# A change to a kernel

A Trainium2 kernel in raw Bass. Each change is traced through the code before it is run; then its result is given, and at the end why.

## The inputs

From the reference program:

~~~python
kernel_name = 'mk_conv_seq_d2_conv_nchw96_r4_490bd8'
~~~

The reference program's inputs, by name, type and shape:

~~~text
x: float32 [4, 24, 64, 64]
L0_conv_rpb_table: float32 [225, 3]
L0_conv_qkv_w: float32 [72, 24]
L0_conv_qkv_b: float32 [72]
L0_conv_proj_w: float32 [24, 24]
L0_conv_proj_b: float32 [24]
L0_conv_norm1_g: float32 [24]
L0_conv_norm1_b: float32 [24]
L0_conv_norm2_g: float32 [24]
L0_conv_norm2_b: float32 [24]
L0_conv_pin_w: float32 [126, 24]
L0_conv_dw_w: float32 [126, 1, 3, 3]
L0_conv_pout_w: float32 [24, 63]
L1_conv_w1: float32 [24, 24]
L1_conv_b1: float32 [24]
L1_conv_g1: float32 [24]
L1_conv_be1: float32 [24]
L1_conv_m1: float32 [24]
L1_conv_v1: float32 [24]
L1_conv_wg: float32 [48, 48]
L1_conv_bg: float32 [48]
L1_conv_gg: float32 [48]
L1_conv_beg: float32 [48]
L1_conv_mg: float32 [48]
L1_conv_vg: float32 [48]
L1_conv_w2: float32 [24, 48]
L1_conv_b2: float32 [24]
L1_conv_g2: float32 [24]
L1_conv_be2: float32 [24]
L1_conv_m2: float32 [24]
L1_conv_v2: float32 [24]
L1_conv_wf1: float32 [96, 24]
L1_conv_bf1: float32 [96]
L1_conv_wf2: float32 [24, 96]
L1_conv_bf2: float32 [24]
~~~

## The kernel

This version passes the check below. Parts that the changes do not touch are left out, as marked.

~~~python
from contextlib import ExitStack
import concourse.bass as bass
from concourse import mybir
F32 = mybir.dt.float32
F32R = mybir.dt.float32r
ALU = mybir.AluOpType
ACT = mybir.ActivationFunctionType
AX = mybir.AxisListType
B, C, H, W = 4, 24, 64, 64
NT = H * W
WS, SHIFT = 8, 4
NH, HD = 3, 8
HID = 63
BC = B * C
G2 = 2 * C
F4 = 4 * C
CH = 512
NCH = NT // CH
WT = WS * WS
NREG = 4
KX = BC + 1 + NREG
TOK = CH // 128
# ... lines 23 to 44 left out
(X_B1, X_G1, X_BE1, X_M1, X_V1, X_B2, X_G2, X_BE2, X_M2, X_V2, X_BF2, X_BNEPS) = range(12)
PAD = 128
VW = 2 * HD + 2
RING = 4
def build(nc, xw, xt, feat, pack, out):
    scratch = nc.dram_tensor("scratch", [B, PAD + C * NT + PAD], F32, kind="Internal").ap()
    with ExitStack() as ctx:
        def sb(stack, name, shape, dt=F32):
            return stack.enter_context(nc.sbuf_tensor(name, shape, dt))
        def sem(name):
            return ctx.enter_context(nc.semaphore(name))
        psum = ctx.enter_context(nc.psum_tensor("psum", [128, 8 * 512], F32))
        def bank(n, cols=512):
            return psum[:, 512 * n:512 * n + cols]
# ... lines 59 to 76 left out
        x1s = sb(until_y, "x1s", [BC, 2, 8, W])
# ... lines 78 to 80 left out
        def wt(name, c0=0, c1=None):
            r, c = PACK[name]
            a = PACK_AT[name]
            return pk[0:r, a + c0:a + (c if c1 is None else c1)]
        def vec(n):
            return wt("vecs", n, n + 1)
        def vec_x(n):
            return wt("vecs_x", n, n + 1)
        wca, wcb = wt("pina"), wt("pinb")
# ... lines 90 to 101 left out
        gel = sb(late, "gel", [64, 4, CH])
        sta2 = sb(late, "sta2", [RS, NT])
        stb2 = sb(late, "stb2", [RS, NT])
        gated = sb(late, "gated", [128, NT])
        gf = sb(late, "gf", [F4, 2, B, CH])
# ... lines 107 to 109 left out
        xj = sb(graph, "xj", [128, 4, CH])
        gg = sb(graph, "gg", [128, 2, 2, CH])
        near = sb(graph, "near", [128, 2, 8, W])
        yo = sb(graph, "yo", [128, 2, CH])
# ... lines 114 to 118 left out
        def stack(n, b):
            return ((sta[0:RS, 0, :], stb[0:RS, 0, :]), (sta[0:RS, 1, :], stb[0:RS, 1, :]),
                    (sta2[:, :], stb2[:, :]), (sta[0:RS, 0, :], stb[0:RS, 0, :]))[b][n]
        stacked = [sta[:, 1, :], stb[:, 1, :]]
        x_in = [sem(f"x_in{n}") for n in range(RING)]
        channels_in = [sem(f"channels_in{n}") for n in range(RING)]
        rows_in, first_in, rpb_in, weights_in = (sem(n) for n in ("rows_in", "first_in", "rpb_in", "weights_in"))
        queries_zeroed, values_zeroed, value_ones, consts_ready, filled = (
            sem(n) for n in ("queries_zeroed", "values_zeroed", "value_ones", "consts_ready", "filled"))
        rpb_ready = sem("rpb_ready")
        positions_ready, one_ready = sem("positions_ready"), sem("one_ready")
        first_k_made, first_q_made, first_keys, first_queries = (
            sem(n) for n in ("first_k_made", "first_q_made", "first_keys", "first_queries"))
        roots_ready, folding, folded = sem("roots_ready"), sem("folding"), sem("folded")
        shift_made, shift_ready = sem("shift_made"), sem("shift_ready")
        sum_ready, mean_ready, cen_ready, sqr_ready, ssq_ready, var_ready, rstd_ready, xhat_ready, xs_turned, \
            xs_ready = (sem(n) for n in ("sum_ready", "mean_ready", "cen_ready", "sqr_ready", "ssq_ready", "var_ready",
                                         "rstd_ready", "xhat_ready", "xs_turned", "xs_ready"))
        x1_turned, sum2_ready, cen2_ready, sqr2_ready, ssq2_ready, var2_ready, rstd2_ready = (
            sem(n) for n in ("x1_turned", "sum2_ready", "cen2_ready", "sqr2_ready", "ssq2_ready", "var2_ready",
                             "rstd2_ready"))
        root_ready = sem("root_ready")
        gained_ready, norm2_ready, y_ready = sem("gained_ready"), sem("norm2_ready"), sem("y_ready")
        y_stored = [sem(f"y_stored{par}") for par in range(2)]
        x1_stored = [sem(f"x1_stored{par}") for par in range(2)]
        q_made, k_made, stq_ready, kmv_ready = (sem(n) for n in ("q_made", "k_made", "stq_ready", "kmv_ready"))
        v_made, val_ready = sem("v_made"), sem("val_ready")
        scores_made, max_ready, diff_ready, turned, probs_ready, mixed = (
            sem(n) for n in ("scores_made", "max_ready", "diff_ready", "turned", "probs_ready", "mixed"))
        rz_ready, ot_ready, out_turned, mt_ready, projected, x1s_ready = (
            sem(n) for n in ("rz_ready", "ot_ready", "out_turned", "mt_ready", "projected", "x1s_ready"))
        bordered, edged = ([sem(f"{name}{n}") for n in range(2)] for name in ("bordered", "edged"))
        pads_in, stack_in = sem("pads_in"), [[sem(f"stack_in{n}{b}") for b in range(B)] for n in range(2)]
        conv_made, gelu_ready, gated_ready = sem("conv_made"), sem("gelu_ready"), sem("gated_ready")
        pout_made, x2_ready, w1_made, h_ready = sem("pout_made"), sem("x2_ready"), sem("w1_made"), sem("h_ready")
        h_doubled = sem("h_doubled")
        gg_ready, gf_ready, x1_zeroed = sem("gg_ready"), sem("gf_ready"), sem("x1_zeroed")
        hpart_ready, hmin_ready = sem("hpart_ready"), sem("hmin_ready")
        rows_ready = sem("rows_ready")
        hcopied, hall_ready = sem("hcopied"), sem("hall_ready")
# ... lines 159 to 165 stand in the diff
        R1, RG, R2, ONE, SPARE = 9, 10, 11, 12, 13
        def col(n, rows=128):
            return small[0:rows, n:n + 1]
        def wait(eng, s, count):
            if isinstance(count, int) and count <= 0:
                return
            eng.wait_ge(s, count)
        def chunk(buf, n):
            return buf[:, bass.ts(n, CH)]
        def own_rows(p):
            return slice(64 * p, 64 * p + 64)
        def other_rows(p):
            return slice(64 * (1 - p), 64 * (1 - p) + 64)
        def identity_of(p, par):
            rows = other_rows(p)
            dst = stq[rows, par, p].rearrange("k w (j q) -> k (w j) q", q=WT)
            return dst, wt("eye", rows.start, rows.stop)[rows].unsqueeze(1).to_broadcast([64, 2 * WS, WT])
        def positions_of(p, par):
            rows = other_rows(p)
            dst = kmv[rows, par, p].rearrange("k w h n -> k w (h n)")
            return dst, wt("rpb")[rows].unsqueeze(1).to_broadcast([64, WS, NH * WT])
        def keys_of(p, h, par, at=7, w0=0, w1=WS):
            rows = own_rows(p)
            return (kmv[rows, par, p, w0:w1, h, :],
                    bank(at, WT * (w1 - w0))[rows].rearrange("k (w n) -> k w n", n=WT), wt("scales", h, h + 1)[rows])
        def queries_of(r, par, at=6, w0=0, w1=WS):
            p, j = divmod(r, 2)
            rows = slice(32 * r, 32 * r + 32)
            return (stq[rows, par, p, w0:w1, WT * j:WT * j + WT],
                    bank(at, WT * (w1 - w0))[rows].rearrange("k (w n) -> k w n", n=WT), wt("scales", 3, 4)[rows])
        FIRST_K, FIRST_Q = (7, 4), (6, 3)
        def y_count(par, b):
            return 16 * (1 if par else 3) * (b + 1)
        def x1_count(par, b):
            return 16 * 5 * (b + 1)
        def store_y(queue, m):
            b, i = divmod(m, 2)
            queue.wait_ge(y_ready, m + 1)
            tokens = scratch[b, PAD:PAD + C * NT].rearrange("(t c) -> t c", c=C)
            def rows_of(row, groups):
                part = tokens[W * row:W * (row + 8 * groups)]
                return part.rearrange("(g p k) c -> p g (k c)", g=groups, k=TOK)
# ... lines 208 to 210 left out
            if i:
                queue.dma_start(rows_of(32 - SHIFT, 4), ytok[:, 1]).then_inc(done, 16)
            else:
                queue.dma_start(rows_of(8 - SHIFT, 3), ytok[:, 0, 1:4]).then_inc(done, 16)
                queue.dma_start(half_of(H - SHIFT), ytok[0:64, 0, 0]).then_inc(done, 16)
                queue.dma_start(half_of(0), ytok[64:128, 0, 0]).then_inc(done, 16)
        def load_stack(queue, b, n):
            c0, c1 = STACKS[n]
            for y in range(3):
                src = scratch[b]
                off = PAD + (y - 1) * W - 1 + c0 * NT
                src = bass.AP(src.tensor, src.offset + off, [[NT, c1 - c0], [1, 3], [1, NT]])
                queue.dma_start(stack(n, b)[y:RS:3], src).then_inc(stack_in[n][b], 16)
        out_rows = out.rearrange("b c h w -> (b c) (h w)")
        def x_of(c):
            return x1[:, c // 4, 8 * (c % 4):8 * (c % 4) + 8].rearrange("p r w -> p (r w)")
        def result_of(c, j, h):
            b, n = 2 * (c // 4) + j, 4 * h + c % 4
            rows = 64 * h + 32 * j
            return out_rows[C * b:C * b + C, n * CH:(n + 1) * CH], yo[rows:rows + C, c % 2, :]
        def store_last(queue, n):
            c = NCH - 1
            queue.wait_ge(yo_ready, NCH)
            for h in range(2):
# ... lines 235 to 242 stand in the diff
        block = ctx.enter_context(nc.Block())
        @block.sync
        def _(sp):
            p0, p1, p2, p3 = PACK_LOADS
            def load_tokens(m):
                if m >= RING:
                    sp.wait_ge(cen_ready, m - RING + 1)
                sp.dma_start(xtok[:, m % RING], xt[:, GR * C * m:GR * C * (m + 1)]).then_inc(x_in[m % RING], 16)
            def load_channels(m):
                if m >= RING:
                    sp.wait_ge(x1s_ready, m - RING + 1)
                sp.dma_start(xin[:, m % RING], chunk(xw, m)).then_inc(channels_in[m % RING], 16)
            def store_x1(m):
                b, i = divmod(m, 2)
                sp.wait_ge(x1s_ready, m + 1)
                if m == 0:
                    sp.wait_ge(x1_zeroed, 1)
                pair, j = divmod(b, 2)
                for g in range(4):
                    src = x1s[C * g:C * g + C, i]
                    def half(h):
                        return x1[64 * h + 32 * j:64 * h + 32 * j + C, pair]
                    if g == 0:
                        sp.dma_start(half(1 - i)[:, H // 2 - SHIFT:H // 2], src[:, 0:SHIFT]).then_inc(x1_stored[i], 16)
                        sp.dma_start(half(i)[:, 0:8 - SHIFT], src[:, SHIFT:8]).then_inc(x1_stored[i], 16)
                    else:
                        sp.dma_start(half(i)[:, 8 * g - SHIFT:8 * g + 8 - SHIFT], src).then_inc(x1_stored[i], 16)
            def wait_for_y(b):
                for par in range(2):
                    sp.wait_ge(y_stored[par], y_count(par, b))
            load_tokens(0)
            sp.dma_start(pk[:, p0:p1], pack[:, p0:p1]).then_inc(first_in, 16)
            sp.dma_start(xs[BC:KX, :, :], feat.rearrange("k (i n) -> k i n", i=2)).then_inc(rows_in, 16)
            sp.dma_start(pk[:, p1:p2], pack[:, p1:p2]).then_inc(rpb_in, 16)
            load_tokens(1)
            load_tokens(2)
            sp.dma_start(pk[:, p2:p3], pack[:, p2:p3]).then_inc(weights_in, 16)
# ... lines 280 to 282 left out
            sp.dma_start(bass.AP(scratch.tensor, 0, [[2 * PAD + C * NT, B], [PAD + C * NT, 2], [1, PAD]]),
                         feat[1:2, 0:2 * B * PAD].rearrange("o (b e n) -> (o b) e n", b=B, e=2))\
                .then_inc(pads_in, 16)
            for m in range(NCH):
                if m + RING < NCH:
                    load_tokens(m + RING)
                if m >= 3:
                    store_y(sp, m - 3)
# ... lines 291 to 294 left out
                if m in (4, 6):
                    if m == 4:
                        sp.wait_ge(pads_in, 16)
                    b = m // 2 - 2
                    wait_for_y(b)
                    load_stack(sp, b, 0)
                    load_stack(sp, b, 1)
            store_y(sp, 5)
            wait_for_y(2)
            sp.wait_ge(scores_made, WS * NCH)
            load_stack(sp, 2, 0)
            load_stack(sp, 2, 1)
            store_x1(6)
            store_x1(7)
            wait_for_y(3)
# ... lines 310 to 322 stand in the diff
                sp.wait_ge(last_stored[par], 16 * B // 2)
        @block.gpsimd
        def _(pool):
            g = nc.gpsimd
            g.memset(col(ONE, 128), 1.0).then_inc(one_ready, 1)
# ... lines 328 to 345 left out
            def centre(m):
                pool.wait_ge(sum_ready, m + 1)
                g.tensor_scalar(mean[:, :], sums[:, 0, :], 1.0 / C, None, ALU.mult).then_inc(mean_ready, 1)
# ... lines 349 to 351 left out
            def first_norm(m):
# ... lines 353 to 357 left out
                g.tensor_tensor(xhat[:, :, :].rearrange("p k (r c) -> p (k r) c", c=C), cen[:, m % 2],
                                rstd[:, 0, :].unsqueeze(2).to_broadcast([128, GR, C]), ALU.mult).then_inc(xhat_ready, 1)
            def second_norm(m):
                b, par = divmod(m, 2)
                pool.wait_ge(cen2_ready, m + 1)
                g.tensor_tensor(gained[:, :, :], cen2[:, par],
                                wt("gain2").unsqueeze(1).to_broadcast([128, GR, C]), ALU.mult)\
# ... lines 365 to 370 left out
                g.tensor_tensor(cen2[:, par], gained[:, :, :],
                                rstd[:, 1, :].unsqueeze(2).to_broadcast([128, GR, C]), ALU.mult).then_inc(norm2_ready, 1)
                pool.wait_ge(norm2_ready, m + 1)
                if b:
                    pool.wait_ge(y_stored[par], y_count(par, b - 1))
                g.tensor_tensor(ytok[:, par].rearrange("p g (k c) -> p k g c", c=C),
                                cen2[:, par].rearrange("p (k g) c -> p k g c", g=4),
                                wt("shift2").unsqueeze(1).unsqueeze(1).to_broadcast([128, TOK, 4, C]), ALU.add)\
                    .then_inc(y_ready, 1)
            def edges(b):
                for n in range(2):
                    image = stack(n, b).rearrange("k (h w) -> k h w", w=W)
                    pool.wait_ge(stack_in[n][b], 48)
                    def mask(part, side):
                        return g.tensor_scalar(part, part, wt("edge", side, side + 1), None, ALU.mult)
# ... lines 386 to 409 left out
                    second_norm(m - 2)
                if m == 6:
                    edges(0)
            edges(1)
            second_norm(6)
# ... lines 415 to 421 stand in the diff
                        pool.dma_start(*result_of(c, j, h)).then_inc(stored[c % 2], 16)
        @block.tensor
        def _(pe):
            mm = nc.tensor.matmul
            def first_qk():
                pe.wait_ge(xs_ready, 1)
                pe.wait_ge(rows_in, 16)
                for half in range(2):
                    part = slice(256 * half, 256 * half + 256)
                    mm(bank(FIRST_K[half], 256), wt("wk"), xs[:, 0, part], start=True, stop=True)                        .then_inc(first_k_made, 1)
                    mm(bank(FIRST_Q[half], 256), wt("wq"), xs[:, 0, part], start=True, stop=True)                        .then_inc(first_q_made, 1)
            def make_q(m):
                pe.wait_ge(xs_ready, m + 1)
                mm(bank(6), wt("wq"), xs[:, m % 2, :], start=True, stop=True).then_inc(q_made, 1)
            def make_k(m):
                wait(pe, x1s_ready, m - 2)
                mm(bank(7), wt("wk"), xs[:, m % 2, :], start=True, stop=True).then_inc(k_made, 1)
            def make_v(m, at=6):
                wait(pe, stq_ready, m)
                for t in range(TOK):
                    l = mm(bank(at)[:, BC * t:BC * t + BC], xs[:, m % 2, 128 * t:128 * t + 128], wt("wv"),
                           start=True, stop=True)
                l.then_inc(v_made, 1)
            def turn_xhat(m, at=6):
                pe.wait_ge(xhat_ready, m + 1)
                for k in range(TOK):
                    l = nc.tensor.transpose(bank(at)[0:BC, 128 * k:128 * k + 128], xhat[:, k, :], wt("eye"))
                l.then_inc(xs_turned, 1)
            def turn_x1(m):
                pe.wait_ge(x1s_ready, m + 1)
                rows = x1s[:, m % 2].rearrange("b r w -> b (r w)").rearrange("b (p k) -> b k p", k=TOK)
                for k in range(TOK):
                    l = nc.tensor.transpose(bank(6)[:, BC * k:BC * k + BC], rows[:, k, :],
                                            wt("eye", 0, BC)[0:BC])
                l.then_inc(x1_turned, 1)
            def scores(m, pair):
# ... lines 458 to 467 left out
                wait(pe, diff_ready, t)
                for w in range(2):
                    s = bank(w, 2 * NH * WT)
                    for p in range(2):
                        l = mm(s[:, NH * WT * p:NH * WT * (p + 1)], stq[:, m % 2, p, 2 * pair + w, :],
                               kmv[:, m % 2, p, 2 * pair + w].rearrange("k h n -> k (h n)"), start=True, stop=True)
                    l.then_inc(scores_made, 1)
            def turn(t):
                pe.wait_ge(diff_ready, t + 1)
                wait(pe, probs_ready, t)
                for k in range(2 * NH):
                    l = nc.tensor.transpose(psum[:, 1024 + 128 * k:1024 + 128 * k + 128],
                                            diff[:, t % 2, k].rearrange("p w n -> p (w n)"), wt("eye"))
                l.then_inc(turned, 1)
            def mix(m, l):
                t, half = 4 * m + l, l // 2
                if l == 0:
                    pe.wait_ge(val_ready, m + 1)
                if l % 2 == 0:
                    wait(pe, ot_ready, 2 * m + half - 1)
                pe.wait_ge(probs_ready, t + 1)
                o = bank(4 + half)
                for k in range(2 * NH):
                    p, h = divmod(k, NH)
                    at = VW * (6 * (l % 2) + k)
                    for j in range(2):
                        part = slice(128 * k + WT * j, 128 * k + WT * j + WT)
                        x = mm(o[WT * j:WT * j + WT, at:at + VW], pt[:, t % 2, part], val[:, m % 2, l, p, j, h, :],
                               start=True, stop=True)
                x.then_inc(mixed, 1)
            def turn_out(m):
                pe.wait_ge(ot_ready, 2 * m + 2)
                for k in range(TOK):
                    l = nc.tensor.transpose(bank(7)[0:BC, 128 * k:128 * k + 128], ot[:, m % 2, BC * k:BC * k + BC],
                                            wt("eye"))
                l.then_inc(out_turned, 1)
            def project(m):
# ... lines 505 to 507 left out
                mm(bank(7)[0:BC], wt("wproj"), mt[:, :], start=True, stop=True).then_inc(projected, 1)
# ... lines 509 to 560 left out
            make_q(1)
            for m in range(NCH):
                attend(m)
            def convolve(u):
                b, c = place_of(u)
# ... lines 566 to 624 stand in the diff
            turn_out(7)
            convolve(1)
            project(7)
            convolve(2)
            pe.wait_ge(cen2_ready, NCH - 1)
            turn_x1(7)
            for u in range(3, B * NCH):
# ... lines 632 to 634 left out
                if u == 16:
                    mm(bank(7)[0:F4, 0:1], wt("wf1")[0:C], col(T2, C), start=True, stop=True).then_inc(shift_made, 1)
# ... lines 637 to 639 left out
                    first_product(OUT_AT[u - 1])
                if u == GRAPH_AT:
                    grapher_in_first(0)
                if 0 <= u - GRAPH_AT - 1 < 4:
                    c = u - GRAPH_AT - 1
# ... lines 645 to 666 stand in the diff
            a = nc.scalar.activation
            def square(k, m):
                centred, consumed, done = ((cen_ready, ssq_ready, sqr_ready), (cen2_ready, ssq2_ready, sqr2_ready))[k]
                act.wait_ge(centred, m + 1)
                wait(act, consumed, m)
                a(sqr[:, k], (cen2 if k else cen)[:, m % 2], ACT.Square).then_inc(done, 1)
            def take_xs(m, at=6):
                act.wait_ge(xs_turned, m + 1)
                wait(act, v_made, m - 1)
                a(xs[0:BC, m % 2, :], bank(at)[0:BC], ACT.Identity, bias=vec(V_N1B), scale=vec(V_N1G))\
                    .then_inc(xs_ready, 1)
            def take_q(m):
                act.wait_ge(q_made, m)
                wait(act, scores_made, WS * (m - 1))
                if m < 2:
                    act.wait_ge(queries_zeroed, m + 1)
                for r in range(4):
                    dst, src, own = queries_of(r, m % 2)
                    l = a(dst, src, ACT.Copy, scale=own)
                l.then_inc(stq_ready, 1)
            def take_first_q():
                act.wait_ge(queries_zeroed, 1)
                for half in range(2):
                    act.wait_ge(first_q_made, half + 1)
                    for r in range(4):
                        dst, src, own = queries_of(r, 0, FIRST_Q[half], 4 * half, 4 * half + 4)
                        l = a(dst, src, ACT.Copy, scale=own)
                    l.then_inc(first_queries, 1)
            def take_k(m, p):
                act.wait_ge(k_made, m)
                wait(act, scores_made, WS * (m - 1))
                for h in range(NH):
                    dst, src, own = keys_of(p, h, m % 2)
                    l = a(dst, src, ACT.Copy, scale=own)
                if p:
                    l.then_inc(kmv_ready, 1)
            def take_v(m, at=6):
                act.wait_ge(v_made, m + 1)
                wait(act, mixed, 4 * (m - 1))
                if m < 2:
                    act.wait_ge(value_ones, 1)
                for w in range(2):
                    rows = slice(64 * w, 64 * w + 64)
                    dst = val[rows, m % 2].rearrange("k t p j h c -> k (t p j h) c")[:, :, HD * w:HD * w + HD]
                    l = a(dst, bank(at)[rows, 0:TOK * BC].rearrange("k (x d) -> k x d", d=HD), ACT.Copy)
                l.then_inc(val_ready, 1)
            def take_out(m):
                act.wait_ge(out_turned, m + 1)
                wait(act, projected, m)
                if m == 0:
                    act.wait_ge(filled, 1)
                a(mt[0:BC, :], bank(7)[0:BC], ACT.Copy).then_inc(mt_ready, 1)
            def exps(t):
                act.wait_ge(turned, t + 1)
                wait(act, mixed, t - 1)
                a(pt[:, t % 2, :], psum[:, 1024:1024 + 768], ACT.Exp).then_inc(probs_ready, 1)
# ... lines 723 to 743 left out
            a(col(SPARE, 128), col(ONE, 128), ACT.Sqrt)
# ... lines 745 to 748 left out
            a(col(R1), vec_x(X_V1), ACT.Sqrt, bias=vec_x(X_BNEPS))
            a(col(R2), vec_x(X_V2), ACT.Sqrt, bias=vec_x(X_BNEPS))
            a(col(RG), wt("vecs_g", 4, 5), ACT.Sqrt, bias=vec_x(X_BNEPS)).then_inc(roots_ready, 1)
            a(col(SPARE + 1, 128), col(ONE, 128), ACT.Exp)
# ... lines 753 to 760 left out
            take_xs(1, 4)
            exps(0)
            take_q(1)
            square(0, 2)
            for m in range(NCH):
# ... lines 766 to 789 stand in the diff
            gelu_c(0)
            take_out(7)
            gelu_c(1)
            for u in range(2, B * NCH):
                gelu_c(u)
# ... lines 795 to 797 left out
                    store_y(act, 6)
                if u == 7:
                    store_y(act, 7)
                if u - 1 in OUT_AT:
                    for part in range(2):
# ... lines 803 to 817 stand in the diff
            v = nc.vector
            def add_up(k, m):
                if k == 0:
                    dve.wait_ge(x_in[m % RING], 16 * (m // RING + 1))
                    wait(dve, cen_ready, min(m, 2))
                    wait(dve, mean_ready, m - 2)
                    src, done = xtok[:, m % RING].rearrange("p (g c) -> p g c", c=C), sum_ready
                else:
                    dve.wait_ge(x1_turned, m + 1)
                    wait(dve, cen2_ready, m)
                    src, done = bank(6)[:, 0:TOK * BC].rearrange("p (g c) -> p g c", c=C), sum2_ready
                v.tensor_reduce(sums[:, k, :], src, AX.X, ALU.add).then_inc(done, 1)
                return src
            def centre(k, m):
                src = add_up(k, m)
                summed, done, dst = ((sum_ready, cen_ready, cen), (sum2_ready, cen2_ready, cen2))[k]
                if k:
                    wait(dve, y_ready, m - 1)
                dve.wait_ge(summed, m + 1)
                v.scalar_tensor_tensor(dst[:, m % 2], sums[:, k, :].unsqueeze(2).to_broadcast([128, GR, C]), -1.0 / C,
                                       src, ALU.mult, ALU.add).then_inc(done, 1)
            def variance(k, m):
# ... lines 840 to 842 left out
                v.tensor_reduce(squares[:, k, :], sqr[:, k], AX.X, ALU.add).then_inc(summed, 1)
                dve.wait_ge(summed, m + 1)
                wait(dve, rooted, m)
                v.tensor_scalar(var[:, k, :], squares[:, k, :], 1.0 / C, LN_EPS, ALU.mult, ALU.add).then_inc(done, 1)
            def first_normalise():
# ... lines 848 to 850 left out
                v.tensor_tensor(xhat[:, :, :].rearrange("p k (r c) -> p (k r) c", c=C), cen[:, 0],
                                rstd[:, 0, :].unsqueeze(2).to_broadcast([128, GR, C]), ALU.mult)\
                    .then_inc(xhat_ready, 1)
            def subtract_max(t):
                slot = t % 2
                wait(dve, turned, t - 1)
                for w in range(2):
                    groups = bank(w, 2 * NH * WT).rearrange("p (g n) -> p g n", n=WT)
# ... lines 859 to 864 left out
            def divide(m, half):
                g = 2 * m + half
                dve.wait_ge(mixed, 2 * g + 2)
                o = bank(4 + half, 12 * VW).rearrange("p (n c) -> p n c", c=VW)
                v.reciprocal(rz[:, half], o[:, :, 2 * HD:VW]).then_inc(rz_ready, 1)
                dve.wait_ge(rz_ready, g + 1)
                wait(dve, out_turned, m - 1)
                v.tensor_tensor(ot[:, m % 2, 2 * BC * half:2 * BC * (half + 1)]
                                .rearrange("p (n w d) -> p n w d", w=2, d=HD),
                                o[:, :, 0:2 * HD].rearrange("p n (w d) -> p n w d", d=HD),
                                rz[:, half].unsqueeze(3).to_broadcast([128, 12, 2, HD]), ALU.mult).then_inc(ot_ready, 1)
            def residual(m):
                b, par = divmod(m, 2)
                dve.wait_ge(projected, m + 1)
                dve.wait_ge(channels_in[m % RING], 16 * (m // RING + 1))
                if b:
                    dve.wait_ge(x1_stored[par], x1_count(par, b - 1))
                    dve.wait_ge(x1_turned, m - 1)
                src = bank(7)[0:BC].rearrange("p (w r s) -> p w r s", r=WS, s=WS)
                add = xin[:, m % RING].rearrange("p (w r s) -> p w r s", r=WS, s=WS)
                dst = x1s[:, par]
                cut = WS - SHIFT
                v.tensor_tensor(dst[:, :, SHIFT:W - cut].rearrange("p r (w s) -> p w r s", s=WS),
                                src[:, 0:WS - 1], add[:, 0:WS - 1], ALU.add)
# ... lines 889 to 919 left out
            def take_first_k(half):
                dve.wait_ge(first_k_made, half + 1)
                for p in range(2):
                    for h in range(NH):
                        dst, src, own = keys_of(p, h, 0, FIRST_K[half], 4 * half, 4 * half + 4)
                        l = v.tensor_scalar(dst, src, own, None, ALU.mult)
# ... lines 926 to 944 left out
            norms = ((S1, R1, vec_x(X_G1), vec_x(X_B1), vec_x(X_M1), vec_x(X_BE1), T1),
                     (S2, R2, vec_x(X_G2), vec_x(X_B2), vec_x(X_M2), vec_x(X_BE2), T2),
                     (SG, RG, wt("vecs_g", 1, 2), wt("vecs_g", 0, 1), wt("vecs_g", 3, 4), wt("vecs_g", 2, 3), TG))
            for s, r, gain, b0, average, beta, t in norms:
                v.tensor_tensor(col(s), col(r), gain, ALU.mult)
                l = v.tensor_tensor(col(t), b0, average, ALU.subtract)
            l.then_inc(folding, 1)
            dve.wait_ge(folding, 2)
            for s, r, gain, b0, average, beta, t in norms:
                l = v.scalar_tensor_tensor(col(t), col(t), col(s), beta, ALU.mult, ALU.add)
            v.tensor_tensor(wca, wca, wt("dwa"), ALU.mult)
            v.tensor_tensor(wcb, wcb, wt("dwb"), ALU.mult).then_inc(folded, 1)
            for m in range(1, NCH):
                attend(m)
            def gate(u):
                b, c = place_of(u)
                dve.wait_ge(gelu_ready, u + 1)
# ... lines 962 to 968 stand in the diff
                    .then_inc(rows_ready, 1)
            def parity_minima(n):
                first = n % 4 == 0
                dve.wait_ge(h_ready, n + 1)
                if n == 0:
                    for par in range(2):
                        dve.wait_ge(y_stored[par], y_count(par, B - 1))
                if n == 4:
                    dve.wait_ge(hall_ready, 1)
                here = chunk(stacked[0], n)
                part = hmin if first else hpart[:, n % 2]
                v.tensor_reduce(part[:, :, :], here.rearrange("p (r q w) -> p q w r", q=2, w=W), AX.X, ALU.min)\
                    .then_inc(hpart_ready, 1)
                if n < NCH - 2:
                    row_minima(n)
# ... lines 984 to 987 left out
            def join_halves(pair):
                wait(dve, near_ready, 8 * pair)
                for h in range(2):
                    l = v.tensor_copy(hall[own_rows(h)], hmin[own_rows(1 - h)])
                l.then_inc(hcopied, 1)
                dve.wait_ge(hcopied, pair + 1)
                v.tensor_tensor(hall[:, :, :], hall[:, :, :], hmin[:, :, :], ALU.min).then_inc(hall_ready, 1)
                dve.wait_ge(hall_ready, pair + 1)
            def nearest(c):
                par = c % 2
# ... lines 998 to 1004 stand in the diff
                for q in range(2):
                    wm = wmin[:, 8 * c:8 * c + 8, :].rearrange("p (r q) x -> p q r x", q=2)[:, q]
                    v.tensor_tensor(near[:, par].rearrange("p (r q) (w x) -> p q r w x", q=2, x=2)[:, q],
                                    hall[:, q, :].rearrange("p (w x) -> p w x", x=2).unsqueeze(1)
                                    .to_broadcast([128, 4, W // 2, 2]),
                                    wm.unsqueeze(2).to_broadcast([128, 4, W // 2, 2]), ALU.min)\
                        .then_inc(near_ready, 1)
                dve.wait_ge(near_ready, 2 * (c + 1))
                v.tensor_tensor(xj[:, c % 4, :], chunk(stacked[0], c), near[:, par].rearrange("p r w -> p (r w)"),
# ... lines 1014 to 1031 stand in the diff
            gate(0)
            residual(7)
            gate(1)
            gate(2)
            centre(1, 7)
            gate(3)
            variance(1, 7)
            for u in range(4, B * NCH):
                gate(u)
                if u == 17:
                    dve.wait_ge(shift_made, 1)
                    v.tensor_tensor(col(BF, F4), bank(7)[0:F4, 0:1], wt("bf1"), ALU.add).then_inc(shift_ready, 1)
                if u in OUT_AT:
                    second_residual(OUT_AT[u])
                if u - 2 in OUT_AT:
                    parity_minima(OUT_AT[u - 2])
# ... lines 1048 to 1075 stand in the diff
    import numpy as np
    f = np.float32
    def stack_rows():
        return [(slice(3 * z + y, RS, 9), y, z) for y in range(3) for z in range(3)]
    x = np.roll(a["x"], (WS - SHIFT, -SHIFT), axis=(2, 3))
    x = x.reshape(B, C, 2, 2, 2, WS, 4, 2, WS).transpose(0, 2, 3, 4, 6, 7, 1, 5, 8)
# ... lines 1082 to 1093 left out
    for b in range(B):
        rows = slice(C * b, C * b + C)
        p["wq"][rows, 32 * b:32 * b + C] = qkv_w[0:C].T
        p["wk"][rows, 32 * b:32 * b + C] = qkv_w[C:2 * C].T
        p["wv"][rows, rows] = qkv_w[2 * C:].T
        p["wq"][BC, 32 * b:32 * b + C] = qkv_b[0:C]
        p["wk"][BC, 32 * b:32 * b + C] = qkv_b[C:2 * C]
        p["wv"][BC, rows] = qkv_b[2 * C:]
# ... lines 1102 to 1111 left out
        for h in range(NH):
            at = 2 * HD * (NH * pair + h) + HD * j
            p["wproj"][at:at + HD, rows] = a["L0_conv_proj_w"][:, HD * h:HD * h + HD].T
        p["wproj"][BC, rows] = a["L0_conv_proj_b"]
        wide = slice(32 * b, 32 * b + C)
        p["pout"][64 * j:64 * j + HID, 32 * j:32 * j + C] = a["L0_conv_pout_w"].T
        wg = a["L1_conv_wg"].T
        cols = slice(64 * j, 64 * j + G2)
        own, other = slice(32 * b, 32 * b + C), slice(32 * (b ^ 1), 32 * (b ^ 1) + C)
        p["wgh"][own, cols], p["wgx"][own, cols] = wg[0:C], wg[C:]
        p["wg"][own, cols], p["wg"][other, cols] = wg[0:C], wg[C:]
        p["w1"][wide, wide] = a["L1_conv_w1"].T
        p["w2"][cols, 32 * j:32 * j + C] = a["L1_conv_w2"].T
        for n, name in enumerate(["bg", "gg", "beg", "mg", "vg"]):
            p["vecs_g"][cols, n] = a["L1_conv_" + name]
        p["wf1"][wide] = a["L1_conv_wf1"].T
# ... lines 1128 to 1134 left out
    for n, name in enumerate(["norm1_g", "norm1_b"]):
        p["vecs"][:, n] = np.tile(a["L0_conv_" + name], B)
# ... lines 1137 to 1139 left out
    for part in range(2):
        outs, src = slice(64 * part, 64 * part + HID), slice(HID * part, HID * part + HID)
        for n, (weights, taps_of) in enumerate((("pina", "dwa"), ("pinb", "dwb"))):
            for rows, y, z in stack_rows():
                p[weights][rows, outs] = pin[src, slice(*STACKS[n])].T
                p[taps_of][rows, outs] = taps[None, src, 3 * y + z]
    p["wf2"][:, 0:C] = a["L1_conv_wf2"].T
    for rows, y, z in stack_rows():
# ... lines 1148 to 1162 left out
~~~

## The check

Each version is built for the chip and then run in the instruction-level simulator with its race detector on. The run must end, and the outputs must be finite and agree with the reference within bounds. A version can fail by a data race, a semaphore race, a deadlock, NaN or inf, wrong values, a read of memory that it has not written, or a refusal by the build. The simulator fills memory that was never written with NaN and refuses most reads of bytes that still belong to an earlier tile.

## Change 1, to the kernel above

~~~diff
--- before.py
+++ after.py
@@ -159,7 +159,7 @@
         near_ready, xj_ready, wg_made = sem("near_ready"), sem("xj_ready"), sem("wg_made")
         w2_made, x3_ready, wf1_made, wf2_made, yo_ready = (
             sem(n) for n in ("w2_made", "x3_ready", "wf1_made", "wf2_made", "yo_ready"))
-        xj_in = [sem(f"xj_in{n}") for n in range(4)]
+        xj_in = [[sem(f"xj_in{n}{a}") for a in range(2)] for n in range(4)]
         stored = [sem(f"stored{par}") for par in range(2)]
         last_stored = [sem(f"last_stored{n}") for n in range(2)]
         S1, T1, S2, T2, SG, TG, BF = 0, 1, 2, 3, 4, 5, 6
@@ -235,8 +235,29 @@
                 queue.dma_start(*result_of(c, n, h)).then_inc(last_stored[n], 16)
         OUT_AT = {16 * (n // 4) + 10 + 2 * (n % 4): n for n in range(NCH - 1)}
         GRAPH_AT = 21
+        LATE = 26
+        def conv_bank(u):
+            return u % 4 if u < LATE else u % 2
+        def bank_free(u):
+            return u - 3 if u < LATE else u - 1
+        def out_bank(n):
+            return 4 if n < 4 else 2
+        def first_bank(n):
+            return 5 if n < 4 else 3
+        def graph_bank(c):
+            return 6 if c < 4 else 0
+        def w2_bank(c):
+            return 4 if c < 4 else 2
+        def result_bank(c):
+            return 4 if c < 2 else 3
         def gates_before_out(n):
             return 16 * (n // 4) + 10 + 2 * (n % 4)
+        def place_xj(queue, c, a):
+            queue.wait_ge(xj_ready, c + 1)
+            for d in range(2):
+                own, other = 64 * a + 32 * d, 64 * a + 32 * (1 - d)
+                queue.dma_start(chunk(stacked[d], c)[other:other + C], xj[own:own + C, c % 4, :])\
+                    .then_inc(xj_in[c % 4][a], 16)
         def place_of(u):
             b, k = divmod(u, NCH)
             return b, 4 * (k % 2) + k // 2
@@ -310,13 +331,8 @@
             sp.wait_ge(conv_made, NCH)
             load_stack(sp, 3, 0)
             load_stack(sp, 3, 1)
-            def place_xj(c):
-                sp.wait_ge(xj_ready, c + 1)
-                for b in range(B):
-                    src, dst = xj[32 * b:32 * b + C, c % 4, :], chunk(stacked[b % 2], c)[32 * (b ^ 1):32 * (b ^ 1) + C]
-                    sp.dma_start(dst, src).then_inc(xj_in[c % 4], 16)
             for c in (1, 2, 3, 5, 6, 7):
-                place_xj(c)
+                place_xj(sp, c, 0)
             store_last(sp, 0)
             for par in range(2):
                 sp.wait_ge(stored[par], 16 * B * (NCH // 2 - par))
@@ -415,7 +431,12 @@
             second_norm(7)
             edges(2)
             edges(3)
+            for c in (1, 2, 3):
+                place_xj(pool, c, 1)
             for c in range(NCH - 1):
+                if c == 2:
+                    for n in (5, 6, 7):
+                        place_xj(pool, n, 1)
                 pool.wait_ge(yo_ready, c + 1)
                 for j in range(2):
                     for h in range(2):
@@ -566,59 +587,64 @@
                 if u % NCH == 0:
                     pe.wait_ge(edged[0], b + 1)
                     pe.wait_ge(edged[1], b + 1)
-                wait(pe, gated_ready, u - 3)
-                mm(bank(u % 4), wca, chunk(stack(0, b), c), start=True, stop=False)
-                mm(bank(u % 4), wcb, chunk(stack(1, b), c), start=False, stop=True).then_inc(conv_made, 1)
+                wait(pe, gated_ready, bank_free(u))
+                mm(bank(conv_bank(u)), wca, chunk(stack(0, b), c), start=True, stop=False)
+                mm(bank(conv_bank(u)), wcb, chunk(stack(1, b), c), start=False, stop=True).then_inc(conv_made, 1)
             def gated_out(n):
                 pe.wait_ge(gated_ready, gates_before_out(n))
-                wait(pe, h_doubled, n)
+                wait(pe, x2_ready, n)
                 for h in range(2):
-                    l = mm(bank(4)[own_rows(h)], wt("pout"), chunk(gated, 4 * h + n % 4), start=True, stop=True)
+                    l = mm(bank(out_bank(n))[own_rows(h)], wt("pout"), chunk(gated, 4 * h + n % 4), start=True, stop=True)
                 l.then_inc(pout_made, 1)
             def first_product(n):
                 pe.wait_ge(x2_ready, n + 1)
-                mm(bank(4), wt("w1"), x_of(n), start=True, stop=True).then_inc(w1_made, 1)
+                wait(pe, h_doubled, n)
+                mm(bank(first_bank(n)), wt("w1"), x_of(n), start=True, stop=True).then_inc(w1_made, 1)
             def grapher_in_first(c):
+                pe.wait_ge(shift_ready, 1)
                 wait(pe, gg_ready, c)
                 for a in range(2):
-                    mm(bank(5 + a), wt("wgh")[own_rows(a)], chunk(stacked[0], c)[own_rows(a)], start=True, stop=False)
+                    mm(bank(graph_bank(c) + a), wt("wgh")[own_rows(a)], chunk(stacked[0], c)[own_rows(a)], start=True, stop=False)
                 pe.wait_ge(xj_ready, c + 1)
                 for a in range(2):
-                    l = mm(bank(5 + a), wt("wgx")[own_rows(a)], xj[own_rows(a), c % 4, :], start=False, stop=True)
+                    l = mm(bank(graph_bank(c) + a), wt("wgx")[own_rows(a)], xj[own_rows(a), c % 4, :], start=False, stop=True)
                 l.then_inc(wg_made, 1)
             def grapher_in(c):
-                pe.wait_ge(xj_in[c % 4], 64 * (c // 4 + 1))
+                for a in range(2):
+                    pe.wait_ge(xj_in[c % 4][a], 32 * (c // 4 + 1))
                 wait(pe, gg_ready, c)
                 for d in range(2):
                     for a in range(2):
-                        l = mm(bank(5 + a)[own_rows(d)], wt("wg", 64 * d, 64 * d + 64)[own_rows(a)],
+                        l = mm(bank(graph_bank(c) + a)[own_rows(d)], wt("wg", 64 * d, 64 * d + 64)[own_rows(a)],
                                chunk(stacked[d], c)[own_rows(a)], start=True, stop=True)
                 l.then_inc(wg_made, 1)
             def grapher_out(c):
-                if c == 0:
-                    pe.wait_ge(shift_ready, 1)
                 wait(pe, x3_ready, c)
                 pe.wait_ge(gg_ready, c + 1)
                 for a in range(2):
-                    l = mm(bank(7)[own_rows(a)], wt("w2"), gg[:, c % 2, a, :], start=True, stop=True)
+                    l = mm(bank(w2_bank(c))[own_rows(a)], wt("w2"), gg[:, c % 2, a, :], start=True, stop=True)
                 l.then_inc(w2_made, 1)
             def mlp_in(c):
                 pe.wait_ge(x3_ready, c + 1)
                 if c == 0:
-                    pe.wait_ge(gated_ready, B * NCH)
+                    pe.wait_ge(gg_ready, 4)
+                    pe.wait_ge(x3_ready, 4)
                 wait(pe, gf_ready, 2 * c)
+                if c <= 2:
+                    wait(pe, yo_ready, c)
                 for b in range(B):
                     rows = slice(32 * b, 32 * b + 32)
-                    l = mm(bank(b)[0:F4], wt("wf1")[rows], x_of(c)[rows], start=True, stop=True)
+                    l = mm(bank(4 + b)[0:F4], wt("wf1")[rows], x_of(c)[rows], start=True, stop=True)
                 l.then_inc(wf1_made, 1)
             def mlp_out(c):
-                if c == 0:
+                if c == 2:
                     pe.wait_ge(h_doubled, NCH)
                 wait(pe, yo_ready, c)
                 for b in range(B):
                     if b % 2 == 0:
-                        pe.wait_ge(gf_ready, 2 * c + b // 2 + 1)
-                    l = mm(bank(4)[32 * b:32 * b + 32], wt("wf2"), gf[:, c % 2, b, :], start=True, stop=True)
+                        pe.wait_ge(gf_ready, 2 * (c + 1) if c < 2 else 2 * c + b // 2 + 1)
+                    l = mm(bank(result_bank(c))[32 * b:32 * b + 32], wt("wf2"), gf[:, c % 2, b, :],
+                           start=True, stop=True)
                 l.then_inc(wf2_made, 1)
             pe.wait_ge(folded, 1)
             convolve(0)
@@ -645,22 +671,26 @@
                     grapher_out(c)
                     if c < 3:
                         grapher_in(c + 1)
+                if u == LATE:
+                    mlp_in(0)
+                if u == LATE + 2:
+                    mlp_out(0)
+                if u == LATE + 3:
+                    mlp_in(1)
+                if u == LATE + 5:
+                    mlp_out(1)
             gated_out(7)
-            mlp_in(0)
+            mlp_in(2)
             first_product(7)
-            mlp_in(1)
-            mlp_out(0)
+            mlp_out(2)
+            mlp_in(3)
             grapher_in_first(4)
-            mlp_out(1)
-            mlp_in(2)
             for c in range(4, NCH):
                 grapher_out(c)
                 if c + 1 < NCH:
                     grapher_in(c + 1)
-                mlp_out(c - 2)
-                mlp_in(c - 1)
-            mlp_out(6)
-            mlp_in(7)
+                mlp_out(c - 1)
+                mlp_in(c)
             mlp_out(7)
         @block.scalar
         def _(act):
@@ -766,24 +796,24 @@
                 attend(m)
             def normed(n, part):
                 act.wait_ge(w1_made, n + 1)
-                a(chunk(stacked[part], n), bank(4), ACT.Identity, bias=col(T1), scale=col(S1))\
+                a(chunk(stacked[part], n), bank(first_bank(n)), ACT.Identity, bias=col(T1), scale=col(S1))\
                     .then_inc((h_ready, h_doubled)[part], 1)
             def gelu_c(u):
                 act.wait_ge(conv_made, u + 1)
                 wait(act, gated_ready, u - 3)
-                a(gel[:, u % 4, :], bank(u % 4)[0:64], ACT.Gelu).then_inc(gelu_ready, 1)
+                a(gel[:, u % 4, :], bank(conv_bank(u))[0:64], ACT.Gelu).then_inc(gelu_ready, 1)
             def gelu_g(c):
                 wait(act, w2_made, c - 1)
                 act.wait_ge(wg_made, c + 1)
-                a(gg[:, c % 2], psum[:, 5 * 512:7 * 512].rearrange("p (a n) -> p a n", a=2), ACT.Gelu, bias=col(TG),
-                  scale=col(SG)).then_inc(gg_ready, 1)
+                a(gg[:, c % 2], psum[:, 512 * graph_bank(c):512 * graph_bank(c) + 1024].rearrange("p (a n) -> p a n", a=2),
+                  ACT.Gelu, bias=col(TG), scale=col(SG)).then_inc(gg_ready, 1)
             def gelu_f(c, half):
                 if c == 0 and half == 0:
                     act.wait_ge(shift_ready, 1)
                 act.wait_ge(wf1_made, c + 1)
                 wait(act, wf2_made, c - 1)
                 a(gf[:, c % 2, 2 * half:2 * half + 2, :],
-                  psum[0:F4, 1024 * half:1024 * half + 1024].rearrange("p (b n) -> p b n", b=2),
+                  psum[0:F4, 2048 + 1024 * half:2048 + 1024 * half + 1024].rearrange("p (b n) -> p b n", b=2),
                   ACT.Gelu, bias=col(BF, F4)).then_inc(gf_ready, 1)
             act.wait_ge(folded, 1)
             square(1, 6)
@@ -803,15 +833,22 @@
                         normed(OUT_AT[u - 1], part)
                 if 0 <= u - GRAPH_AT < 4:
                     gelu_g(u - GRAPH_AT)
-            gelu_f(0, 0)
+                if u in (LATE, LATE + 1):
+                    gelu_f(0, u - LATE)
+                if u in (LATE + 3, LATE + 4):
+                    gelu_f(1, u - LATE - 3)
+            gelu_f(2, 0)
             normed(7, 0)
-            gelu_f(0, 1)
+            gelu_f(2, 1)
             normed(7, 1)
-            for c in range(1, NCH):
+            gelu_f(3, 0)
+            gelu_f(3, 1)
+            gelu_g(4)
+            for c in range(4, NCH):
+                if c + 1 < NCH:
+                    gelu_g(c + 1)
                 gelu_f(c, 0)
                 gelu_f(c, 1)
-                if c + 3 < NCH:
-                    gelu_g(c + 3)
             store_last(act, 1)
         @block.vector
         def _(dve):
@@ -962,7 +999,7 @@
                 if b >= 2:
                     dve.wait_ge(pout_made, c % 4 + 1)
                 v.tensor_tensor(gated[64 * (b % 2):64 * (b % 2) + 64, c * CH:(c + 1) * CH],
-                                bank(u % 4)[64:128], gel[:, u % 4, :], ALU.mult).then_inc(gated_ready, 1)
+                                bank(conv_bank(u))[64:128], gel[:, u % 4, :], ALU.mult).then_inc(gated_ready, 1)
             def row_minima(n):
                 v.tensor_reduce(wmin[:, 8 * n:8 * n + 8, :],
                                 chunk(stacked[0], n).rearrange("p (r x q) -> p r q x", q=2, x=W // 2), AX.X, ALU.min)\
@@ -998,7 +1035,8 @@
                 if c == 4:
                     dve.wait_ge(wg_made, 1)
                 elif c > 4:
-                    dve.wait_ge(xj_in[c % 4], 64)
+                    for a in range(2):
+                        dve.wait_ge(xj_in[c % 4][a], 32)
                 if c >= 6:
                     dve.wait_ge(rows_ready, c + 1)
                 wait(dve, xj_ready, c - 1)
@@ -1014,18 +1052,18 @@
                                 ALU.subtract).then_inc(xj_ready, 1)
             def second_residual(n):
                 dve.wait_ge(pout_made, n + 1)
-                if n == 0:
+                if n % 4 == 0:
                     for par in range(2):
-                        dve.wait_ge(x1_stored[par], x1_count(par, B - 1))
-                v.tensor_tensor(x_of(n), bank(4), x_of(n), ALU.add).then_inc(x2_ready, 1)
+                        dve.wait_ge(x1_stored[par], x1_count(par, 2 * (n // 4) + 1))
+                v.tensor_tensor(x_of(n), bank(out_bank(n)), x_of(n), ALU.add).then_inc(x2_ready, 1)
             def add_shortcut(c):
                 dve.wait_ge(w2_made, c + 1)
                 dve.wait_ge(w1_made, c + 1)
-                v.scalar_tensor_tensor(x_of(c), bank(7), col(S2), x_of(c), ALU.mult, ALU.add).then_inc(x3_ready, 1)
+                v.scalar_tensor_tensor(x_of(c), bank(w2_bank(c)), col(S2), x_of(c), ALU.mult, ALU.add).then_inc(x3_ready, 1)
             def finish(c):
                 dve.wait_ge(wf2_made, c + 1)
                 wait(dve, stored[c % 2], 16 * B * (c // 2))
-                v.tensor_scalar(yo[:, c % 2, :], bank(4), vec_x(X_BF2), None, ALU.add).then_inc(yo_ready, 1)
+                v.tensor_scalar(yo[:, c % 2, :], bank(result_bank(c)), vec_x(X_BF2), None, ALU.add).then_inc(yo_ready, 1)
             centre(1, 6)
             divide(7, 1)
             variance(1, 6)
@@ -1048,28 +1086,30 @@
                 if u == GRAPH_AT - 3:
                     join_halves(0)
                     nearest(0)
-                if GRAPH_AT - 3 < u <= GRAPH_AT:
-                    nearest(u - GRAPH_AT + 3)
+                    nearest(1)
+                if u in (GRAPH_AT - 2, GRAPH_AT - 1):
+                    nearest(u - GRAPH_AT + 4)
                 if 0 <= u - GRAPH_AT - 1 < 4:
                     add_shortcut(u - GRAPH_AT - 1)
+                if u == LATE + 3:
+                    finish(0)
+            finish(1)
             second_residual(7)
             parity_minima(6)
             parity_minima(7)
             join_halves(1)
             nearest(4)
-            finish(0)
+            finish(2)
             nearest(5)
             row_minima(6)
-            finish(1)
-            for c in range(4, NCH):
+            nearest(6)
+            add_shortcut(4)
+            finish(3)
+            row_minima(7)
+            nearest(7)
+            for c in range(5, NCH):
                 add_shortcut(c)
-                if c == 4:
-                    nearest(6)
-                    row_minima(7)
-                if c == 5:
-                    nearest(7)
-                finish(c - 2)
-            finish(6)
+                finish(c - 1)
             finish(7)
     return nc
 def lay_out(a):
~~~

### Trace

1. Hunks in order.
 - `xj_in` becomes 4x2 semaphores.
 - New bank helpers appear. Conv uses `u % 4`, then `u % 2` from u=26. Out uses 4, then 2. First product uses 5, then 3. Graph uses 6/7, then 0/1. w2 uses 4, then 2. Result uses 4, then 3.
 - `place_xj` is shared, with SP taking a=0 and Pool a=1.
 - The PE functions take the new banks and waits, and mlp_in uses banks 4..7.
 - mlp_in/out 0 and 1 move into the u loop (26, 28, 29, 31), and the PE tail is reordered.
 - ACT reads the new banks and its gelu_f/gelu_g order changes.
 - DVE: `gate` and the residuals take the new banks, nearest(1) moves to u=18, finish(0) to u=29, and the tail is reordered. second_residual's `x1_stored` wait is split by pair.

2. Is the xj placement the same set of copies? With b=2a+d, own=32b, other=32(b^1) and the target is stacked[d]. a=1, d=0 reads 64..87 and writes 96..119, as b=2 did. Two DMAs give 32 per half. PE waits `32 * (c // 4 + 1)`: 32 for c=1, 64 for c=5. Before xj[1] is rewritten, nearest(5) waits both halves at 32, so c=5's increments cannot fill the first count. Slot 0 is never placed; nearest(4) waits `wg_made` 1. Closed.

3. Can a placement overtake normed(c,1), which writes all rows of chunk c of stacked[1]? For c=1..3, nearest runs at u=18..20 after gate(18), whose gelu_c(18) follows normed(3,1) (ACT u=17) on the in-order ACT queue. For c=5,6, join_halves(1) follows h_ready 8, which comes after normed(6,1). For c=7, nearest(7) follows finish(3), which needs gf_ready 8 from gelu_f(3,1), queued after normed(7,1). Ordered.

4. Conv banks at the switch. u=26 uses bank 0 and waits gated_ready 25, so gate(24), bank 0's last reader, is done. u=27 uses bank 1 and waits 26, covering gate(25). u=28 waits 27, covering gate(26). Each gate follows its gelu through `gelu_ready`. No bank is overwritten early.

5. Out and first product. gated_out(0) at u=10 uses bank 4, after divide on the DVE queue. gated_out(1) waits x2_ready 1. first_product(0) uses bank 5 after x2_ready 1, itself after divide(7,1). gated_out(4) uses bank 2, last conv u=22, and waits gated_ready 26. first_product(4) uses bank 3, last conv u=23. Later ones wait `x2_ready` n and `h_doubled` n. Reuse is protected.

6. Graph banks 6/7 at u=21. Bank 7 held the shift product of u=16, and `pe.wait_ge(shift_ready, 1)` moved into grapher_in_first covers its reader. Bank 6's centre(1,7) precedes that on DVE. grapher_out(0) writes bank 4 after first_product(3) waited x2_ready 4. Good.

7. mlp_in(0) at u=26 writes banks 4..7. x3_ready 4 frees bank 4. gg_ready 4 frees 6/7 and, through ACT order after normed(3,1), bank 5. mlp_out(0) at u=28 writes bank 4 after gf_ready 2, so both gelu_f reads are over. mlp_in(1) at u=29 waits yo_ready 1. mlp_out(1) at u=31 waits gf_ready 4. mlp_in(2) waits yo_ready 2. mlp_out(2) moves to bank 3 after h_doubled 8, hence after normed(7,1). mlp_in(3) waits gf_ready 6. From there banks 4..7 have only gelu_f as reader.

8. Can the loop lock? PE u=29 waits finish(0), which sits after gate(29) on DVE. gate(29) needs convolve(29), whose position is in the unseen lines around 632, but the old body's convolve is used unchanged at the head. ACT u=27 does normed(4), which needs first_product(4) at PE u=27, which needs x2_ready 5 from DVE u=26. ACT u=29 does normed(5), then gelu_f(1,0) after wf1_made 2. No cycle appears.

9. Tail. gated_out(7) waits gated_ready 32, so banks 0/1 are free for grapher_in_first(4). That waits xj_ready 5. DVE reaches nearest(4) through h_ready 8, which needs first_product(7), already issued. grapher_out(4) takes bank 2 after x2_ready 8. grapher_in(5) waits xj_in[1] 64, and nearest(5) precedes add_shortcut(4). mlp_out(3) waits yo_ready 3 from finish(2). mlp_in(4) waits x3_ready 5. ACT runs gelu_g(4), gelu_g(5), gelu_f(4): wg_made 6 precedes wf1_made 5 on PE. For c=7, DVE's w2_made 8 needs gg_ready 8, from gelu_g(7) at ACT c=6. The tail drains.

10. Pool: it waits for xj_ready 8 before storing c=2. nearest(7) follows finish(3), which needs stored[1] 64, from the c=1 store already issued. finish(4), needing stored[0] 128, comes after nearest(7). No deadlock. SP's closing counts 256 and 192 still match seven stores.

11. Row minima: row_minima(6) gives rows_ready 7 before nearest(6), and row_minima(7) gives 8 before nearest(7). join_halves(1) waits near_ready 8, which is four nearests of two. Correct.

12. The narrowed wait: second_residual(0) now waits x1_stored 160, and n=4 waits 320. Pair 0 of x1 comes from b=0,1, and each b adds 80 per parity. residual for b=2 waited 160 before x1s was rewritten, so 160 means b=1 landed. Pair 1 is first touched at n=4. For x1 itself this closes.

13. Does the old 320 at u=10 also protect x1s, the source of store_x1(6) and (7)? x1s lives in `until_y`, and xj, gg and near live in `graph`, written from u=18. parity_minima(0) waits y_stored, which implies turn_x1(7) has read x1s but not that the x1 DMAs have. If a graph buffer takes x1s's bytes, nothing printed orders the DMA read before the write until u=26, counting only waits on `x1_stored`. The allocation order and the remaining allocations are left out, so the overlap cannot be established.

14. Weighing: banks, counts and queue order all close on printed lines. The riskiest new access in view is mlp_in(0) over banks 4..7, closed by `pe.wait_ge(gg_ready, 4)` and `pe.wait_ge(x3_ready, 4)`. The remaining danger is the possible data race on x1s's memory from step 13. The forecast is a pass, with that reservation.

Verdict before the run: it passes the check (chance of passing: 60 in 100).

### Result

The version failed with a data race.

~~~text
RaceCondition: Single-core race (core 0)
WRITE(gg) without proper synchronization with prior op READ(x1s) that updates x1_stored0 to 256, but this WRITE only waited on x1_stored0 >= 240. The prior op is SDMA packets on HWDGE queue of SP (qSPDynamicHW) engines 0,1,2,3,4,5,6,7,8,9,10,11 (#81 on engine 0).
Prior Instruction I-163 :  SP DMACopy wait:S[x1s_ready]>=7 out=[dt.float32@x1_set+397056:[[4096, 24], [1, 256]]] in=[dt.float32@x1s_set:[[1024, 24], [1, 256]]] queue=qSPDynamicHW mode=Copy oob_is_err=True cce_op=AluOpType.bypass single_packet=False ant_dge_precooked=False  update:S[x1_stored0]+=16
Current Instruction I-2378 : ACT Activation wait:S[wg_made]>=1 out=[dt.float32@gg_set:[[2048, 128], [1, 1024]]] in=[dt.float32@psum_set+3072:[[4096, 128], [1, 1024]], dt.float32@small_set+5:[[16, 128], [1, 1]], dt.float32@small_set+4:[[16, 128], [1, 1]], 0] func=ActivationFunctionType.Gelu  update:S[gg_ready]++1
~~~

## Trying a fix

Step 13 found it: `gg` shares bytes with `x1s`. I-163 is `store_x1(6)`'s first DMA, 240 to 256 on `x1_stored0`; ACT inherits only 240 from `residual`. Full 320 on both parities belongs in `parity_minima(0)`, before every later `graph` write, leaving `second_residual(0)` narrowed.

~~~diff
--- before.py
+++ after.py
@@ -1011,4 +1011,5 @@
                     for par in range(2):
                         dve.wait_ge(y_stored[par], y_count(par, B - 1))
+                        dve.wait_ge(x1_stored[par], x1_count(par, B - 1))
                 if n == 4:
                     dve.wait_ge(hall_ready, 1)
~~~

DVE waits 320 at u=12; `xj_ready`, then `wg_made`, carry that to `gelu_g(0)`, and `near` and `xj` follow in DVE order. Both last stores need only `x1s_ready` 7 and 8, given by u=1, so no cycle arises. The count is the old one. What remains is a left-out buffer reached between u=10 and u=12, or a second fault in the reordered tail that the race hid; a pass is likelier. Chance of passing: 83 in 100.

The patched version passed the check.

The run confirms that the reported race is gone and that the added order does not block; the patched version was not run on a chip. The patch is a cure, keeps the early `second_residual(0)`, and gives up overlap of the last x1 stores with the minima from u=12. The 320 wait at n=4 now adds nothing. A wait in `nearest(0)`, at u=18, would also precede `gg`. "need only `x1s_ready` 7 and 8" is false: on SP both also follow `scores_made` 64 and stack loads.

## Why change 1 failed

A DMA's reads of its source are known to be over by its full semaphore count; that rule comes from the Trainium skill's DMA page. Before the change, the n=0 wait in `second_residual` asked for `x1_count(par, B - 1)` and so also told the engines that the last stores had finished with their source. The narrowed wait still covers what `second_residual(0)` touches in `x1`, but it says nothing of the last two stores' reads of `x1s`, whose bytes `gg` shares, as the message shows.

Harm on a chip is unclear. That page says a later descriptor's completion on the same queue and engine implies earlier reads are done. The stack loads printed behind those copies on SP are b=3's. PE waits for them through `edged` only at u=24, after it issues at u=21 the product that `gelu_g(0)` reads, so they do not show that the reads of `x1s` are over by then. Not run.

The trace in hindsight. Step 13 reached the place and then let it go. It asked whether the old 320 protected `x1s` as well, and found that "nothing printed orders the DMA read before the write until u=26". Yet the verdict was a pass, because the overlap "cannot be established". The addresses are indeed left out, but `x1s` stands on `until_y` and `gg` on `graph`, two separate stacks, and the first name suggests memory given up once y is made. That made reuse the likely reading. Step 14 then said that "banks, counts and queue order all close on printed lines", although step 13 had left the reads of `x1s` open, and named `mlp_in(0)` as the riskiest access.

Step 12's arithmetic is right, but it judged the narrowed wait for x1 alone. Step 13 could also have noted that all five copies of each of the last two stores were left unconfirmed.

To carry over. When a wait on a store's semaphore is narrowed, check the source buffer of the remaining DMAs as well as their destination, and treat buffers on differently scoped allocation stacks as possibly sharing bytes.
